# A change to a kernel

A Trainium2 kernel in raw Bass. Each change is traced through the code before it is run; then its result is given, and at the end why.

## The inputs

The reference program's inputs, by name, type and shape:

~~~text
L0_attn_x: float32 [4, 512, 256]
L0_attn_B: float32 [128, 256]
L0_attn_C: float32 [256, 128]
L0_attn_D: float32 [256]
L0_ffn_gate_w: float32 [8, 256]
L0_ffn_w1: float32 [8, 512, 256]
L0_ffn_w2: float32 [8, 256, 512]
L0_ffn_w3: float32 [8, 512, 256]
L0_c: float32 [4, 256]
L0_wmod: float32 [256, 1536]
~~~

## The kernel

This version passes the check below. Parts that the changes do not touch are left out, as marked.

~~~python
from contextlib import ExitStack
import concourse.bass as bass
from concourse import mybir
P = 128
BATCH, SEQ, D, NSTATE = 4, 512, 256, 128
E, I, TOPK = 8, 512, 2
TOKENS = BATCH * SEQ
TILES = TOKENS // P
PB = SEQ // P
KD = D // P
KI = I // P
SLOT_TILES = TOKENS * TOPK // P + E - 1
ALWAYS = TOKENS * TOPK // P + E // 2
W3 = KD * I
W2 = 2 * W3
WSTEP = W2 + KI * D
MROW = 3 * D
PIECES = 3
GROUPS = 4
ROWS = 4
EPS = 1e-5
JITTER2 = 0.02
FAR = -3.0e38
F32 = mybir.dt.float32
BF16 = mybir.dt.bfloat16
F16 = mybir.dt.float16
I32 = mybir.dt.int32
U32 = mybir.dt.uint32
ALU = mybir.AluOpType
ACT = mybir.ActivationFunctionType
AX_X = mybir.AxisListType.X
C_ID = 0
C_UP = C_ID + P
C_IOTA = C_UP + P
C_TOK = C_IOTA + P
C_TIE = C_TOK + 2 * TILES
C_TRASH = C_TIE + E
C_BEFORE = C_TRASH + 1
C_END = C_BEFORE + E * E
def build(nc, x_in, bT_in, c_in, dT_in, gw_in, w_in, cond_in, wmod_in, const_in, out):
    ctx = ExitStack()
    with ctx:
        def sb(name, cols, dt=F32):
            return ctx.enter_context(nc.sbuf_tensor(name, [P, cols], dt))
        def sem(name):
            return ctx.enter_context(nc.semaphore(name))
        h2_dram = nc.dram_tensor("h2_gb_rows", (TOKENS, 2 * D), F32, kind="Internal").ap()
        mod_dram = nc.dram_tensor("mod_rows", (BATCH, 3 * D), F32, kind="Internal").ap()
# ... lines 49 to 58 left out
        WC = KD * BATCH
# ... lines 60 to 74 left out
        var_eps2 = sb("var_eps2", PB)
        minus_mean2 = sb("minus_mean2", PB)
        rstd2 = sb("rstd2", PB)
        shift2 = sb("shift2", PB)
        minus_half = sb("minus_half", PB)
        work = sb("work", 4 * PB * D)
        xhat = work[:, 0:PB * D]
        xhat2 = [work[:, PB * D:2 * PB * D], sb("xhat2_odd", PB * D)]
        hT = work[:, 2 * PB * D:3 * PB * D]
        h2T = work[:, 3 * PB * D:4 * PB * D]
        c_scaled = xhat2[0]
        stateT = sb("stateT", SEQ)
        h2 = sb("h2", 2 * PB * D)
        R = PB * E
        TE = TILES * E
        NP = TOPK * TILES
        logit = sb("logit", 2 * TE)
        logit_abs = sb("logit_abs", TE)
        top = sb("top", NP)
        tie = sb("tie", TE)
        tie_max = sb("tie_max", TILES)
        pick = sb("pick", 2 * TE)
        below = sb("below", 2 * TE)
        scale = sb("scale", TE)
        keep = sb("keep", 2 * TE)
        expo = sb("expo", 2 * TE)
        expo_sum = sb("expo_sum", NP)
        gate = sb("gate", NP)
        both = sb("both", TE, BF16)
        upper_b = sb("upper_b", P, BF16)
        ones_b = sb("ones_b", P, BF16)
        slot_of = sb("slot_of", TE)
        slot_pick = sb("slot_pick", 2 * TE)
        slot = sb("slot", NP)
        slot_i = sb("slot_i", NP, I32)
        lo_i = sb("lo_i", NP, I32)
        hi_i = sb("hi_i", NP, I32)
        lo_h = sb("lo_h", NP, F16)
        lo_hot = attn_w[:, :].bitcast(F16)[:, 0:NP * P]
        cnt_i = sb("cnt_i", E, I32)
        tiles_i = sb("tiles_i", E, I32)
        tiles_of = sb("tiles_of", E)
        tiles_before = sb("tiles_before", E * E)
        first_slot = sb("first_slot", E)
        end_tile = sb("end_tile", E)
        hi_h = sb("hi_h", NP, F16)
        gate_hi = sb("gate_hi", NP, F16)
        gate_lo = sb("gate_lo", NP, F16)
        gate_rest = sb("gate_rest", NP)
        iota_h = sb("iota_h", P, F16)
        past = sb("past", SLOT_TILES * E)
        expert_f = sb("expert_f", SLOT_TILES)
        expert_off = sb("expert_off", SLOT_TILES, I32)
        load_need = sb("load_need", SLOT_TILES, I32)
        tiles_used = sb("tiles_used", 1, I32)
        warm_in = sb("warm_in", 512, BF16)
        HV = 3 * SLOT_TILES
        hi_hot = sb("hi_hot", NP * SLOT_TILES, F16)
        hi_val = wmod[:, :].bitcast(F16)[:, 0:NP * HV]
        slot_tab = sb("slot_tab", HV)
        slot_gate = sb("slot_gate", SLOT_TILES)
# ... lines 136 to 148 left out
        bank = [ctx.enter_context(nc.psum_tensor(f"bank{n}", [P, 512], F32)) for n in range(8)]
# ... lines 150 to 156 left out
        logit_ps = bank[7][:, 0:R]
        rank_ps = bank[2][:, 0:TE]
        count_ps = bank[7][:, 0:E]
        col_a_ps = bank[7]
# ... lines 161 to 197 left out
        rstd2_ready = sem("rstd2_ready")
        shift2_ready = sem("shift2_ready")
        xhat_ready = sem("xhat_ready")
        xhatT_ready = sem("xhatT_psum_ready")
        hT_ready = sem("hT_ready")
        state_ps_ready = sem("state_psum_ready")
        state_ready = sem("state_ready")
        attn_ready = sem("attn_psum_ready")
        x1_ready = sem("x1_ready")
        xhat2_ready = sem("xhat2_ready")
        h2_scaled = sem("h2_scaled")
        h2_ready = sem("h2_ready")
        h2T_ps_ready = sem("h2T_psum_ready")
        h2T_ready = sem("h2T_ready")
        logits_ready = sem("logits_psum_ready")
        logits_out = sem("logits_copied")
        h2_stored = [sem("h2_rows_stored_even"), sem("h2_rows_stored_odd")]
        gb_stored = sem("gb_rows_stored")
        x1_stored = sem("x1_stored_to_output")
        both_ready = sem("both_choices_ready")
        dve_done = sem("vector_step_done")
        below_ready = sem("distances_ready")
        expo_ready = sem("exponentials_ready")
        rank_ready = sem("ranks_psum_ready")
        count_ready = sem("expert_totals_ready")
        lo_hot_ready = sem("slot_in_tile_one_hots_ready")
        tok_vals_ready = sem("token_values_ready")
        table_ps_ready = sem("slot_table_psum_ready")
        from_ready = sem("rows_to_fetch_ready")
        table_ready = sem("slot_tables_ready")
        hots_ready = sem("slot_tile_one_hots_ready")
        gate_vals_ready = sem("gate_values_ready")
        idx_ready = sem("row_indices_copied")
        rows_loaded = [sem(f"rows_gathered{n}") for n in range(ROWS)]
        rowsT_ps_ready = sem("rowsT_psum_ready")
        rowsT_ready = sem("rowsT_ready")
        up1_ready = sem("up1_psum_ready")
        up3_ready = sem("up3_psum_ready")
        silu_ready = sem("silu_ready")
        act_ready = sem("act_ready")
        actT_ps_ready = sem("actT_psum_ready")
        actT_ready = sem("actT_ready")
        y_ready = sem("y_psum_ready")
        y_gated_ready = sem("y_gated_ready")
        y_added = sem("y_added_to_output")
        block = ctx.enter_context(nc.Block())
        UNROLL = 4
        LAST = ALWAYS - 1
        HEAD = 2 + (LAST - 2) % UNROLL
        assert UNROLL == ROWS and (LAST - HEAD) % UNROLL == 0
        MORE = range(ALWAYS, SLOT_TILES)
        def slots_used(engine):
            return engine.value_load(tiles_used[0:1, 0:1], min_val=0, max_val=SLOT_TILES)
        @block.sync
        def _(sp):
            def x_rows(ap, b, n):
                return ap[b * SEQ:(b + n) * SEQ, :].rearrange("(j p) d -> p j d", p=P)
            def tiles(t, b, n):
                return t[:, b * PB * D:(b + n) * PB * D].rearrange("p (j d) -> p j d", d=D)
            def load_piece(n):
                part = WSTEP // PIECES
                sp.dma_start(w[:, bass.ds(n * part, part)], w_in[:, bass.ds(n * part, part)]).then_inc(w_loaded, 16)
            half = KD * MROW
            sp.dma_start(cond[:, :], cond_in).then_inc(cond_loaded, 16)
# ... lines 262 to 273 left out
            sp.wait_ge(mod_stored, 16)
            sp.dma_start(mod_all[:, :], mod_dram.rearrange("(a b) c -> a (b c)", a=1).to_broadcast((P, BATCH * MROW)))\
                .then_inc(mod_spread, 16)
            sp.wait_ge(mod_spread, 16)
            with sp.Fori(0, BATCH) as b:
                sp.dma_start(h2_dram[bass.ds(b * SEQ, SEQ), D:2 * D].rearrange("(j p) d -> p j d", p=P),
                             mod_all[:, bass.ds(b * MROW + 2 * D, D)].unsqueeze(1).to_broadcast((P, PB, D)))\
                    .then_inc(gb_stored, 16)
            load_piece(0)
            with sp.Fori(0, BATCH // 2) as pair:
                for odd in range(2):
                    b = pair * 2 + odd
                    sp.wait_ge(x1_ready, 2 * b + 2)
                    sp.dma_start(out[bass.ds(b * SEQ, SEQ), :].rearrange("(j p) d -> p j d", p=P),
                                 x[:, bass.ds(b * (PB * D), PB * D)].rearrange("p (j d) -> p j d", d=D))\
                        .then_inc(x1_stored, 16)
                    sp.wait_ge(h2_ready, b + 1)
                    sp.dma_start(h2_dram[bass.ds(b * SEQ, SEQ), 0:D].rearrange("(j p) d -> p j d", p=P),
                                 h2[:, odd * PB * D:(odd + 1) * PB * D].rearrange("p (j d) -> p j d", d=D))\
                        .then_inc(h2_stored[odd], 16)
            with sp.Fori(1, PIECES * E) as n:
                sp.wait_ge(w_loaded, 16 * n)
                load_piece(n)
        NG = NP // GROUPS
        CHOICE_PARTS = ((0, TILES - PB), (TILES - PB, TILES))
        def by_tile(ap, g):
            return ap[:, g * NG:(g + 1) * NG].unsqueeze(2).to_broadcast((P, NG, SLOT_TILES))
        def tile_hots(g):
            return hi_hot[:, g * NG * SLOT_TILES:(g + 1) * NG * SLOT_TILES].rearrange("p (n s) -> p n s", s=SLOT_TILES)
        def tile_values(g, m):
            vals = hi_val[:, g * NG * HV:(g + 1) * NG * HV].rearrange("p (n v) -> p n v", v=HV)
            return vals[:, :, m * SLOT_TILES:(m + 1) * SLOT_TILES]
        @block.gpsimd
        def _(pool):
            pool.memset(warm_in[:, :], 1.0).then_inc(warm_set, 1)
            pool.memset(minus_half[:, :], -0.5).then_inc(consts_set, 1)
            pool.memset(ones_b[:, :], 1.0).then_inc(consts_set, 1)
            pool.wait_ge(consts_set, 2)
            def power1(b):
                pool.wait_ge(var_ready, b + 1)
                pool.tensor_tensor(rstd[:, :], var_eps[:, :], minus_half[:, :], ALU.pow).then_inc(rstd_ready, 1)
            def power2(b):
                pool.wait_ge(var2_ready, b + 1)
                if b:
                    pool.wait_ge(xhat2_ready, PB * b)
                pool.tensor_tensor(rstd2[:, :], var_eps2[:, :], minus_half[:, :], ALU.pow).then_inc(rstd2_ready, 1)
                pool.wait_ge(rstd2_ready, b + 1)
                pool.tensor_tensor(shift2[:, :], minus_mean2[:, :], rstd2[:, :], ALU.mult).then_inc(shift2_ready, 1)
            def row(b, m):
                return mod_all[:, b * MROW + m * D:b * MROW + (m + 1) * D].unsqueeze(1).to_broadcast((P, PB, D))
            def h2_tiles(b):
                return h2[:, (b % 2) * PB * D:(b % 2 + 1) * PB * D].rearrange("p (j d) -> p j d", d=D)
            def scale_h2(b):
                pool.wait_ge(xhat2_ready, PB * (b + 1))
                if b >= 2:
                    pool.wait_ge(h2_stored[b % 2], 16 * (b // 2))
                pool.tensor_tensor(h2_tiles(b), xhat2[b % 2].rearrange("p (j d) -> p j d", d=D), row(b, 1), ALU.mult)\
                    .then_inc(h2_scaled, 1)
            def shift_h2(b):
                pool.wait_ge(h2_scaled, b + 1)
                pool.tensor_tensor(h2_tiles(b), h2_tiles(b), row(b, 0), ALU.add).then_inc(h2_ready, 1)
            power1(0)
            power1(1)
            power1(2)
            power2(0)
            power1(3)
            pool.wait_ge(mod_spread, 16)
            scale_h2(0)
            power2(1)
            shift_h2(0)
            scale_h2(1)
            power2(2)
            shift_h2(1)
            power2(3)
            for b in (2, 3):
                scale_h2(b)
                shift_h2(b)
            for g in range(GROUPS):
                pool.wait_ge(hots_ready, g + 1)
                for m, val in enumerate((gate_hi, gate_lo)):
                    pool.tensor_tensor(tile_values(g, m + 1), tile_hots(g), by_tile(val, g), ALU.mult)\
                        .then_inc(gate_vals_ready, 1)
            copies = pool.alloc_register("index_copies")
            def copy_index(now, table, s, count):
                pool.tensor_copy(now, table[:, bass.ds(s, 1)]).then_inc(idx_ready, 1)
                if count is None:
                    pool.reg_add(copies, copies, 1)
                    count = copies
                pool.wait_ge(gb_stored, 16 * BATCH)
                pool.wait_ge(idx_ready, count)
            def fetch(s, h, count=None):
                copy_index(from_now[:, h:h + 1], row_from, s, count)
                pool.indirect_dma_start(rows[h], None, h2_dram,
                                        bass.IndirectOffsetOnAxis(ap=from_now[:, h:h + 1], axis=0))\
                    .then_inc(rows_loaded[h], 16)
            def add_back(s, count=None):
                pool.wait_ge(y_gated_ready, s + 1)
                copy_index(to_now[:, :], row_to, s, count)
                pool.indirect_dma_start(out, bass.IndirectOffsetOnAxis(ap=to_now[:, :], axis=0), y_gated,
                                        None, compute_op=ALU.add).then_inc(y_added, 16)
            pool.wait_ge(from_ready, 1)
            for odd in range(2):
# ... lines 376 to 397 left out
            def finish(s_now, last, copies_made):
                for s in range(s_now, last + 2):
                    if s + 2 <= last and last == LAST:
                        fetch(s + 2, (s + 2) % ROWS, copies_made + 1)
                        copies_made += 1
                    pool.wait_ge(y_added, 16 * (s - 1))
                    add_back(s - 1, copies_made + 1)
                    copies_made += 1
                pool.wait_ge(y_added, 16 * (last + 1))
                return copies_made
# ... lines 408 to 415 left out
        def _(act):
            act.wait_ge(cond_loaded, 16)
            act.activation(cond_silu[:, :], cond[:, :], ACT.Silu).then_inc(cond_done, 1)
            def modulate(b):
                for k in range(KD):
                    act.wait_ge(xhatT_ready, KD * b + k + 1)
                    act.activation(hT[:, k * SEQ:(k + 1) * SEQ], xhatT_ps[k][:, :], ACT.Identity,
                                   bias=mod_col[:, k * BATCH + b:k * BATCH + b + 1],
                                   scale=mod_col[:, WC + k * BATCH + b:WC + k * BATCH + b + 1]).then_inc(hT_ready, 1)
            def state(b):
                act.wait_ge(state_ps_ready, b + 1)
                act.activation(stateT[:, :], state_ps[:, :], ACT.Tanh).then_inc(state_ready, 1)
            def normalize2(b):
                act.wait_ge(shift2_ready, b + 1)
                if b >= 2:
                    act.wait_ge(h2_scaled, b - 1)
                    act.wait_ge(h2T_ps_ready, b - 1)
                for q in range(PB):
                    act.activation(xhat2[b % 2][:, q * D:(q + 1) * D], x[:, (b * PB + q) * D:(b * PB + q + 1) * D], ACT.Identity,
                                   bias=shift2[:, q:q + 1], scale=rstd2[:, q:q + 1]).then_inc(xhat2_ready, 1)
            def modulate2(b):
                for k in range(KD):
                    act.wait_ge(h2T_ps_ready, b + 1)
                    act.activation(h2T[:, k * SEQ:(k + 1) * SEQ], h2T_ps[k][:, :], ACT.Identity,
                                   bias=mod_col[:, 3 * WC + k * BATCH + b:3 * WC + k * BATCH + b + 1],
                                   scale=mod_col[:, 4 * WC + k * BATCH + b:4 * WC + k * BATCH + b + 1]).then_inc(h2T_ready, 1)
            act.wait_ge(row_a_ready, 1)
            act.activation(mod_row[0:BATCH, 2 * D:3 * D], row_a_ps[1][0:BATCH, 0:D], ACT.Copy).then_inc(row_a_done, 1)
            act.wait_ge(modcol_done, 1)
            modulate(0)
            def diagonals(b):
                for k in range(KD):
                    last = act.activation(diag[:, b * D + k * P:b * D + (k + 1) * P], ident, ACT.Copy,
                                          scale=ga_d[:, k * BATCH + b:k * BATCH + b + 1])
                last.then_inc(diag_ready, 1)
            def copy_c_ga(n):
                act.wait_ge(c_ga_ps_ready, n + 1)
                act.activation(c_ga[:, n * 512:(n + 1) * 512], c_ga_ps[n][:, :], ACT.Copy).then_inc(c_ga_ready, 1)
            act.wait_ge(const_loaded, 16)
            act.wait_ge(ga_d_ready, 1)
            diagonals(0)
            copy_c_ga(0)
            state(0)
            copy_c_ga(1)
            for b in range(1, BATCH):
                diagonals(b)
            for b in range(BATCH):
                if b + 1 < BATCH:
                    act.wait_ge(attn_ready, 2 * (b + 1))
                    modulate(b + 1)
                    state(b + 1)
                if b == 1:
                    act.wait_ge(modcol_done, 2)
                if b >= 2:
                    act.wait_ge(logits_ready, b - 1)
                if b >= 1:
                    modulate2(b - 1)
                normalize2(b)
            act.wait_ge(logits_ready, BATCH - 1)
            modulate2(BATCH - 1)
            for n, (j0, j1) in enumerate(CHOICE_PARTS):
                for c in range(TOPK):
                    cols = slice(c * TE + j0 * E, c * TE + j1 * E)
                    act.wait_ge(below_ready, TOPK * n + c + 1)
                    act.activation(expo[:, cols], below[:, cols], ACT.Exp, scale=-1.0).then_inc(expo_ready, 1)
            for g in range(GROUPS):
                act.wait_ge(hots_ready, g + 1)
                for n in range(NG):
                    act.activation(tile_values(g, 0)[:, n, :], tile_hots(g)[:, n, :], ACT.Copy,
                                   scale=const[:, C_TOK + g * NG + n:C_TOK + g * NG + n + 1]).then_inc(tok_vals_ready, 1)
            act.activation(cond_silu[:, :], cond[:, :], ACT.Silu)
            def copy_rowsT(s):
                act.wait_ge(rowsT_ps_ready, s + 1)
                act.activation(rowsT, rowsT_ps[:, 0:KD * P], ACT.Copy).then_inc(rowsT_ready, 1)
            act.wait_ge(table_ready, 1)
            used = slots_used(act)
            copy_rowsT(0)
            def tile(s, more=True):
                act.wait_ge(up1_ready, s + 1)
                act.activation(silu, up1_ps[:, :], ACT.Silu).then_inc(silu_ready, 1)
                if more:
                    copy_rowsT(s + 1)
                act.wait_ge(actT_ps_ready, s + 1)
                act.activation(actT, actT_ps[:, :], ACT.Copy).then_inc(actT_ready, 1)
            for s in range(HEAD):
                tile(s)
            with act.Fori(0, (LAST - HEAD) // UNROLL) as r:
                s0 = r * UNROLL + HEAD
                for u in range(UNROLL):
# ... lines 505 to 511 left out
        def _(pe):
            def transpose_xhat(b):
                pe.wait_ge(xhat_ready, b + 1)
                for k in range(KD):
                    for q in range(PB):
                        last = pe.transpose(xhatT_ps[k][:, q * P:(q + 1) * P],
                                            xhat[:, q * D + k * P:q * D + (k + 1) * P], ident)
                    last.then_inc(xhatT_ready, 1)
            def mod_rows(ps, half):
                for n, (col, width) in enumerate(((0, 512), (512, 256))):
                    for k in range(KD):
                        c0 = (half * KD + k) * MROW + col
                        last = pe.matmul(ps[n][0:BATCH, 0:width], cond_silu[:, k * BATCH:(k + 1) * BATCH],
                                         wmod[:, c0:c0 + width], start=(k == 0), stop=(k == KD - 1))
                return last
            def mod_columns(ps, ms):
                for n, m in enumerate(ms):
                    for c in range(KD):
                        last = pe.matmul(ps[:, n * WC + c * BATCH:n * WC + (c + 1) * BATCH],
                                         mod_row[0:BATCH, m * D + c * P:m * D + (c + 1) * P], ident[0:BATCH, 0:BATCH],
                                         start=True, stop=True)
                return last
            def keep_warm(n):
                for _ in range(n):
                    pe.matmul(warm_ps[:, :], warm_in[:, 0:P], warm_in[:, :], start=True, stop=True)
            def state_in(b):
                for k in range(KD):
                    pe.wait_ge(hT_ready, KD * b + k + 1)
                    last = pe.matmul(state_ps[:, :], bT[:, k * NSTATE:(k + 1) * NSTATE], hT[:, k * SEQ:(k + 1) * SEQ],
                                     start=(k == 0), stop=(k == KD - 1))
                last.then_inc(state_ps_ready, 1)
# ... lines 543 to 556 left out
            def transpose_xhat2(b):
                for q in range(PB):
                    pe.wait_ge(xhat2_ready, PB * b + q + 1)
                    for k in range(KD):
                        last = pe.transpose(h2T_ps[k][:, q * P:(q + 1) * P],
                                            xhat2[b % 2][:, q * D + k * P:q * D + (k + 1) * P], ident)
                last.then_inc(h2T_ps_ready, 1)
            def logits(b):
                pe.wait_ge(h2T_ready, KD * (b + 1))
                for q in range(PB):
                    for k in range(KD):
                        last = pe.matmul(logit_ps[:, q * E:(q + 1) * E],
                                         h2T[:, k * SEQ + q * P:k * SEQ + (q + 1) * P], gw[:, k * E:(k + 1) * E],
                                         start=(k == 0), stop=(k == KD - 1))
                last.then_inc(logits_ready, 1)
            pe.wait_ge(warm_set, 1)
            keep_warm(14)
            pe.wait_ge(cond_done, 1)
            pe.wait_ge(wmod_a_loaded, 16)
# ... lines 576 to 582 left out
            def transpose_c(n):
                pe.wait_ge(hT_ready, n + 1)
                pe.wait_ge(c_scaled_ready, n + 1)
                for i in range(4):
                    last = pe.transpose(c_ga_ps[n][:, i * P:(i + 1) * P], c_scaled[:, (4 * n + i) * P:(4 * n + i + 1) * P],
                                        ident)
                last.then_inc(c_ga_ps_ready, 1)
# ... lines 590 to 593 left out
            for b in range(BATCH):
# ... lines 595 to 615 left out
                if b >= 2:
                    logits(b - 2)
            keep_warm(6)
            pe.wait_ge(logits_out, BATCH - 2)
            logits(BATCH - 2)
            transpose_xhat2(BATCH - 1)
            keep_warm(5)
            pe.wait_ge(logits_out, BATCH - 1)
            logits(BATCH - 1)
            keep_warm(10)
            pe.wait_ge(both_ready, 2)
            for j in range(TILES):
                last = pe.matmul(count_ps, ones_b[:, :], both[:, j * E:(j + 1) * E],
                                 start=(j == 0), stop=(j == TILES - 1))
            last.then_inc(count_ready, 1)
            pe.matmul(rank_ps, upper_b[:, :], both[:, :], start=True, stop=False)
            for d in range(1, TILES):
                last = pe.matmul(rank_ps[:, d * E:TE], ones_b[:, :], both[:, 0:TE - d * E],
                                 start=False, stop=(d == TILES - 1))
            last.then_inc(rank_ready, 1)
            keep_warm(28)
            for g in range(GROUPS):
                pe.wait_ge(lo_hot_ready, g + 1)
                pe.wait_ge(tok_vals_ready, NG * (g + 1))
                pe.wait_ge(gate_vals_ready, 2 * (g + 1))
                for n in range(g * NG, (g + 1) * NG):
                    last = pe.matmul(tab_ps[:, 0:HV], lo_hot[:, n * P:(n + 1) * P], hi_val[:, n * HV:(n + 1) * HV],
                                     start=(n == 0), stop=(n == NP - 1))
                if g == GROUPS - 2:
                    keep_warm(3)
            last.then_inc(table_ps_ready, 1)
            keep_warm(22)
            def transpose_rows(s, h, count):
                pe.wait_ge(rows_loaded[h], count)
                for k in range(KD):
                    last = pe.transpose(rowsT_ps[:, k * P:(k + 1) * P], rows[h][:, k * P:(k + 1) * P], ident)
                last.then_inc(rowsT_ps_ready, 1)
            def weights_needed(s):
                return pe.value_load(load_need[0:1, bass.ds(s, 1)], min_val=16 * PIECES, max_val=16 * PIECES * E)
            def up(s, off, need):
                pe.wait_ge(rowsT_ready, s + 1)
                pe.wait_ge(w_loaded, need)
                for m, ps, done in ((0, up1_ps, up1_ready), (W3, up3_ps, up3_ready)):
                    for k in range(KD):
                        last = pe.matmul(ps[:, :], rowsT[:, k * P:(k + 1) * P], w[:, bass.ds(off + m + k * I, I)],
                                         start=(k == 0), stop=(k == KD - 1))
                    last.then_inc(done, 1)
            def down(s, off):
                pe.wait_ge(actT_ready, s + 1)
                for k in range(KI):
                    last = pe.matmul(y_ps[:, 0:D], actT[:, k * P:(k + 1) * P], w[:, bass.ds(off + W2 + k * D, D)],
                                     start=(k == 0), stop=(k == KI - 1))
                last.then_inc(y_ready, 1)
            def transpose_act(s):
                pe.wait_ge(act_ready, s + 1)
                for k in range(KI):
                    last = pe.transpose(actT_ps[:, k * P:(k + 1) * P], act_[:, k * P:(k + 1) * P], ident)
                last.then_inc(actT_ps_ready, 1)
            def weight_column(s):
                return pe.value_load(expert_off[0:1, bass.ds(s, 1)], min_val=0, max_val=(E - 1) * WSTEP)
            pe.wait_ge(table_ready, 1)
            transpose_rows(0, 0, 16)
            up(0, weight_column(0), weights_needed(0))
            def step(s, h, count, off, with_down=True):
                off = off + [weight_column(s + 1)]
                need = weights_needed(s + 1)
                transpose_rows(s + 1, h, count)
                if with_down:
                    down(s - 1, off[0])
                transpose_act(s)
                up(s + 1, off[2], need)
                return off[1:]
            off = [None, weight_column(0)]
            off = step(0, 1, 16, off, False)
            for s in range(1, HEAD):
                if s >= 2:
                    pe.wait_ge(y_gated_ready, s - 1)
                off = step(s, (s + 1) % ROWS, 16 * ((s + 1) // ROWS + 1), off)
            with pe.Fori(0, (LAST - HEAD) // UNROLL) as r:
                s0 = r * UNROLL + HEAD
                off = [weight_column(s0 - 1), weight_column(s0)]
                for u in range(UNROLL):
                    s = s0 + u
                    pe.wait_ge(y_gated_ready, s - 1)
                    off = step(s, (HEAD + u + 1) % ROWS, 16 * (r + (HEAD + u + 1) // ROWS + 1), off)
            def finish(last):
                pe.wait_ge(y_gated_ready, last - 1)
                down(last - 1, weight_column(last - 1))
                transpose_act(last)
                pe.wait_ge(y_gated_ready, last)
                down(last, weight_column(last))
            used = slots_used(pe)
            finish(LAST)
            with pe.If(used > ALWAYS):
                transpose_rows(ALWAYS, ALWAYS % ROWS, 16 * (ALWAYS // ROWS + 1))
                up(ALWAYS, weight_column(ALWAYS), weights_needed(ALWAYS))
                off = [None, weight_column(ALWAYS)]
                for s in MORE[:-1]:
                    pe.wait_ge(y_gated_ready, s - 1)
                    off = step(s, (s + 1) % ROWS, 16 * ((s + 1) // ROWS + 1), off, s > ALWAYS)
                finish(SLOT_TILES - 1)
        @block.vector
        def _(dve):
            steps = [0]
            def link(ins):
                ins.then_inc(dve_done, 1)
                steps[0] += 1
                dve.wait_ge(dve_done, steps[0])
            def x_tile(b, q):
                return x[:, (b * PB + q) * D:(b * PB + q + 1) * D]
            def moments(st, mv):
                for q in range(PB):
                    last = dve.bn_aggr(mv[:, q * 2:(q + 1) * 2], st[:, q * 6:(q + 1) * 6])
                link(last)
            def statistics(b):
                for q in range(PB):
                    last = dve.bn_stats(stats[:, q * 6:(q + 1) * 6], x_tile(b, q))
                link(last)
                moments(stats, mean_var)
                dve.tensor_scalar(var_eps[:, :], mean_var[:, 1:2 * PB:2], EPS, None, ALU.add).then_inc(var_ready, 1)
            def normalize(b):
                dve.wait_ge(rstd_ready, b + 1)
                if b:
                    dve.wait_ge(xhatT_ready, KD * b)
                for q in range(PB):
                    last = dve.tensor_scalar(xhat[:, q * D:(q + 1) * D], x_tile(b, q),
                                             mean_var[:, 2 * q:2 * q + 1], rstd[:, q:q + 1],
                                             ALU.subtract, ALU.mult)
                last.then_inc(xhat_ready, 1)
            def residual(b):
                for g in range(2):
                    dve.wait_ge(attn_ready, 2 * b + g + 1)
                    xs = x[:, (b * PB + 2 * g) * D:(b * PB + 2 * g + 2) * D]
                    dve.tensor_tensor(xs, attn_ps[g][:, :], xs, ALU.add).then_inc(x1_ready, 1)
                    dve.wait_ge(x1_ready, 2 * b + g + 1)
                    for q in (2 * g, 2 * g + 1):
# ... lines 752 to 754 left out
                if b:
                    dve.wait_ge(shift2_ready, b)
                dve.tensor_scalar(minus_mean2[:, :], mean_var2[:, 0:2 * PB:2], -1.0, None, ALU.mult)
                dve.tensor_scalar(var_eps2[:, :], mean_var2[:, 1:2 * PB:2], EPS, None, ALU.add).then_inc(var2_ready, 1)
            def copy_logits(b):
                dve.wait_ge(logits_ready, b + 1)
                dve.tensor_copy(logit[:, b * R:(b + 1) * R], logit_ps).then_inc(logits_out, 1)
            def clamp_gate(out_, in_, t_sign, t_abs):
                dve.tensor_scalar(t_sign, in_, 0.0, 2.0, ALU.is_ge, ALU.mult)
                link(dve.scalar_tensor_tensor(t_abs, in_, -1.0, in_, ALU.mult, ALU.max))
                link(dve.tensor_scalar(t_abs, t_abs, 0.25, None, ALU.max))
                return dve.scalar_tensor_tensor(out_, t_sign, -1.0, t_abs, ALU.add, ALU.mult)
            dve.wait_ge(x_first_loaded, 16)
            statistics(0)
            normalize(0)
            dve.wait_ge(row_a_ready, 1)
            dve.tensor_copy(mod_row[0:BATCH, 0:D], row_a_ps[0][0:BATCH, 0:D])
            dve.tensor_scalar(mod_row[0:BATCH, D:2 * D], row_a_ps[0][0:BATCH, D:2 * D], 1.0, None, ALU.add)\
                .then_inc(row_a_done, 1)
            dve.wait_ge(const_loaded, 16)
            dve.tensor_copy(upper_b[:, :], const[:, C_UP:C_UP + P])
            dve.tensor_copy(iota_h[:, :], const[:, C_IOTA:C_IOTA + P])
            dve.wait_ge(col_a_ready, 1)
            dve.tensor_copy(mod_col[:, 0:3 * WC], col_a_ps[:, 0:3 * WC]).then_inc(modcol_done, 1)
# ... lines 779 to 782 left out
            dve.tensor_tensor(ga_d[:, :].rearrange("p (k b) -> p k b", b=BATCH),
                              ga.rearrange("p (k b) -> p k b", b=BATCH),
                              dT[:, :].unsqueeze(2).to_broadcast((P, KD, BATCH)), ALU.mult).then_inc(ga_d_ready, 1)
            for b in range(BATCH):
                for k in range(KD):
                    last = dve.tensor_scalar(c_scaled[:, (b * KD + k) * P:(b * KD + k + 1) * P],
                                             c_nat[:, k * P:(k + 1) * P],
                                             mod_col[:, 2 * WC + k * BATCH + b:2 * WC + k * BATCH + b + 1], None, ALU.mult)
                if b % 2:
                    last.then_inc(c_scaled_ready, 1)
# ... lines 793 to 797 left out
            dve.tensor_copy(mod_row[0:BATCH, MROW:MROW + D], g0[0:BATCH, 0:D])
            dve.tensor_scalar(mod_row[0:BATCH, MROW + D:MROW + 2 * D], g0[0:BATCH, D:2 * D], 1.0, None, ALU.add)\
                .then_inc(row_b_done, 1)
            dve.tensor_copy(gb, g1[0:BATCH, 0:D]).then_inc(row_b_done, 1)
# ... lines 802 to 809 left out
            for b in range(1, BATCH):
# ... lines 811 to 815 left out
                if b >= 2:
                    copy_logits(b - 2)
            def je(ap):
                return ap.rearrange("p (j e) -> p j e", e=E)
            def part(t, c, j0, j1, width=E):
                return t[:, (c * TILES + j0) * width:(c * TILES + j1) * width]
            def choose(j0, j1):
                n = j1 - j0
                tie_w = const[:, C_TIE:C_TIE + E].unsqueeze(1).to_broadcast((P, n, E))
                ties = je(part(tie, 0, j0, j1))
                tie_top = part(tie_max, 0, j0, j1, 1)
                link(dve.scalar_tensor_tensor(part(logit_abs, 0, j0, j1), part(logit, 0, j0, j1), -1.0,
                                              part(logit, 0, j0, j1), ALU.mult, ALU.max))
                for c in range(TOPK):
                    score, picks = je(part(logit, c, j0, j1)), je(part(pick, c, j0, j1))
                    tops = part(top, c, j0, j1, 1)
                    link(dve.tensor_reduce(tops, score, AX_X, ALU.max))
                    link(dve.tensor_tensor(picks, score, tops.unsqueeze(2).to_broadcast((P, n, E)), ALU.is_equal))
                    link(dve.tensor_tensor(ties, picks, tie_w, ALU.mult))
                    link(dve.tensor_reduce(tie_top, ties, AX_X, ALU.max))
                    link(dve.tensor_tensor(picks, ties, tie_top.unsqueeze(2).to_broadcast((P, n, E)), ALU.is_equal))
                    if c == 0:
                        link(dve.scalar_tensor_tensor(je(part(logit, 1, j0, j1)), picks, FAR, score, ALU.mult, ALU.add))
                dve.tensor_tensor(part(both, 0, j0, j1), part(pick, 0, j0, j1), part(pick, 1, j0, j1), ALU.add)\
                    .then_inc(both_ready, 1)
            def thresholds(j0, j1, n_before):
                n = j1 - j0
                for c in range(TOPK):
                    tops = part(top, c, j0, j1, 1).unsqueeze(2).to_broadcast((P, n, E))
                    far, scales = je(part(below, c, j0, j1)), je(part(scale, 0, j0, j1))
                    dve.tensor_tensor(far, tops, je(part(logit, c, j0, j1)), ALU.subtract).then_inc(below_ready, 1)
                    link(dve.tensor_tensor(scales, je(part(logit_abs, 0, j0, j1)), tops, ALU.max))
                    dve.wait_ge(below_ready, n_before + c + 1)
                    link(dve.scalar_tensor_tensor(je(part(keep, c, j0, j1)), scales, JITTER2, far,
                                                  ALU.mult, ALU.is_ge))
            copy_logits(BATCH - 2)
            dve.wait_ge(logits_out, BATCH - 1)
            choose(*CHOICE_PARTS[0])
            thresholds(*CHOICE_PARTS[0], 0)
            copy_logits(BATCH - 1)
            dve.wait_ge(logits_out, BATCH)
            choose(*CHOICE_PARTS[1])
            thresholds(*CHOICE_PARTS[1], TOPK)
            dve.wait_ge(count_ready, 1)
            link(dve.tensor_scalar(cnt_i[:, :], count_ps, float(P - 1), None, ALU.add))
            link(dve.tensor_scalar(tiles_i[:, :], cnt_i[:, :], 7, None, ALU.arith_shift_right))
            link(dve.tensor_copy(tiles_of[:, :], tiles_i[:, :]))
            link(dve.tensor_tensor(je(tiles_before[:, :]), tiles_of[:, :].unsqueeze(1).to_broadcast((P, E, E)),
                                   je(const[:, C_BEFORE:C_BEFORE + E * E]), ALU.mult))
            link(dve.tensor_reduce(first_slot[:, :], je(tiles_before[:, :]), AX_X, ALU.add))
            dve.wait_ge(rank_ready, 1)
            link(dve.tensor_tensor(je(slot_of[:, :]), je(rank_ps), first_slot[:, :].unsqueeze(1).to_broadcast((P, TILES, E)),
                                   ALU.add))
            link(dve.tensor_tensor(slot_pick[:, :].rearrange("p (c r) -> p c r", r=TE),
                                   pick[:, :].rearrange("p (c r) -> p c r", r=TE),
                                   slot_of[:, :].unsqueeze(1).to_broadcast((P, TOPK, TE)), ALU.mult))
            link(dve.tensor_reduce(slot[:, :], je(slot_pick[:, :]), AX_X, ALU.add))
            link(dve.tensor_copy(slot_i[:, :], slot[:, :]))
            dve.tensor_scalar(lo_i[:, :], slot_i[:, :], P - 1, None, ALU.bitwise_and)
            link(dve.tensor_scalar(hi_i[:, :], slot_i[:, :], 7, None, ALU.arith_shift_right))
            dve.tensor_copy(lo_h[:, :], lo_i[:, :])
            dve.tensor_copy(hi_h[:, :], hi_i[:, :])
            dve.wait_ge(expo_ready, 2 * TOPK)
            link(dve.tensor_tensor(keep[:, :], keep[:, :], expo[:, :], ALU.mult))
            link(dve.tensor_reduce(expo_sum[:, :], je(keep[:, :]), AX_X, ALU.add))
            link(dve.reciprocal(gate[:, :], expo_sum[:, :]))
            link(dve.tensor_copy(gate_hi[:, :], gate[:, :]))
            link(dve.tensor_tensor(gate_rest[:, :], gate[:, :], gate_hi[:, :], ALU.subtract))
            link(dve.tensor_scalar(gate_lo[:, :], gate_rest[:, :], 2048.0, None, ALU.mult))
            for g in range(GROUPS):
                dve.tensor_tensor(tile_hots(g), iota_h[:, 0:SLOT_TILES].unsqueeze(1).to_broadcast((P, NG, SLOT_TILES)),
                                  by_tile(hi_h, g), ALU.is_equal).then_inc(hots_ready, 1)
                dve.tensor_tensor(lo_hot[:, g * NG * P:(g + 1) * NG * P].rearrange("p (n l) -> p n l", l=P),
                                  iota_h[:, :].unsqueeze(1).to_broadcast((P, NG, P)),
                                  lo_h[:, g * NG:(g + 1) * NG].unsqueeze(2).to_broadcast((P, NG, P)), ALU.is_equal)\
                    .then_inc(lo_hot_ready, 1)
            link(dve.tensor_scalar(end_tile[:, :], first_slot[:, :], 1.0 / P, None, ALU.mult))
            link(dve.tensor_tensor(end_tile[:, :], end_tile[:, :], tiles_of[:, :], ALU.add))
            iota = const[:, C_IOTA:C_IOTA + P]
            link(dve.tensor_tensor(past[0:1, :].rearrange("p (s e) -> p s e", e=E),
                                   iota[0:1, 0:SLOT_TILES].unsqueeze(2).to_broadcast((1, SLOT_TILES, E)),
                                   end_tile[0:1, :].unsqueeze(1).to_broadcast((1, SLOT_TILES, E)), ALU.is_ge))
            link(dve.tensor_reduce(expert_f[0:1, :], past[0:1, :].rearrange("p (s e) -> p s e", e=E), AX_X, ALU.add))
            link(dve.tensor_scalar(expert_f[0:1, :], expert_f[0:1, :], float(E - 1), None, ALU.min))
            dve.tensor_copy(tiles_used[0:1, :], end_tile[0:1, E - 1:E])
            dve.tensor_scalar(expert_off[0:1, :], expert_f[0:1, :], float(WSTEP), None, ALU.mult)
            dve.tensor_scalar(load_need[0:1, :], expert_f[0:1, :], 16.0 * PIECES, 16.0 * PIECES, ALU.mult, ALU.add)
            dve.wait_ge(table_ps_ready, 1)
            dve.tensor_scalar(row_from[:, :], tab_ps[:, 0:SLOT_TILES], -1.0, 0.0, ALU.add, ALU.max).then_inc(from_ready, 1)
            link(dve.tensor_copy(slot_tab[:, :], tab_ps[:, 0:HV]))
            token1 = slot_tab[:, 0:SLOT_TILES]
            link(dve.tensor_scalar(empty[:, :], token1, 0.0, const[:, C_TRASH:C_TRASH + 1], ALU.is_equal, ALU.mult))
            dve.scalar_tensor_tensor(row_to[:, :], token1, -1.0, empty[:, :], ALU.add, ALU.add)\
                .then_inc(table_ready, 1)
            link(dve.scalar_tensor_tensor(slot_gate[:, :], slot_tab[:, 2 * SLOT_TILES:3 * SLOT_TILES], 1.0 / 2048.0,
                                          slot_tab[:, SLOT_TILES:2 * SLOT_TILES], ALU.mult, ALU.add))
            def gate_up(s):
                dve.wait_ge(silu_ready, s + 1)
                dve.wait_ge(up3_ready, s + 1)
                dve.tensor_tensor(act_, silu, up3_ps[:, :], ALU.mult).then_inc(act_ready, 1)
            def gate_y(s, h, wait_added=True):
                dve.wait_ge(y_ready, s + 1)
                if wait_added:
                    dve.wait_ge(y_added, 16 * s)
                dve.scalar_tensor_tensor(y_gated, y_ps[:, 0:D], slot_gate[:, bass.ds(s, 1)], rows[h][:, D:2 * D],
                                         ALU.mult, ALU.mult).then_inc(y_gated_ready, 1)
            used = slots_used(dve)
            gate_up(0)
# ... lines 924 to 942 left out
def kernel(**inputs):
# ... lines 944 to 946 left out
    def rows_by_chunk(a):
        c = a.shape[0] // P
        return np.ascontiguousarray(a.reshape(c, P, -1).transpose(1, 0, 2).reshape(P, -1))
    def experts(a):
        t = a.transpose(0, 2, 1)
        e, n, m = t.shape
        return t.reshape(e, n // P, P, m).transpose(2, 0, 1, 3).reshape(P, e, -1)
# ... lines 954 to 958 left out
    const[:, C_TOK:C_TOK + 2 * TILES] = 1 + np.arange(P)[:, None] + P * np.tile(np.arange(TILES), 2)
# ... lines 960 to 974 left out
    aps = [nc.dram_tensor(n, a.shape, F32, kind="ExternalInput").ap() for n, a in feeds.items()]
    out = nc.dram_tensor("out", (TOKENS + P, D), F32, kind="ExternalOutput").ap()
# ... lines 977 to 980 left out
~~~

## The check

Each version is built for the chip and then run in the instruction-level simulator with its race detector on. The run must end, and the outputs must be finite and agree with the reference within bounds. A version can fail by a data race, a semaphore race, a deadlock, NaN or inf, wrong values, a read of memory that it has not written, or a refusal by the build. The simulator fills memory that was never written with NaN and refuses most reads of bytes that still belong to an earlier tile. The race detector takes semaphore waits and drains, with what follows from them, as order. Queue order serves between TensorE's matmuls and transposes, except in the row-tile case below; on another engine it does not order a compute instruction's write after an earlier compute instruction's read, whatever the distance. It also counts as data races, when nothing orders them, two engines on one PSUM bank and 32-partition quadrant, reads included; two matmuls from different row tiles of one tiling mode into one bank and quadrant; and two Pool instructions in which different Q7 cores both read or both write the same 16 partitions, the cores being counted from each operand's start partition. A wait on an engine's compute instruction covers its earlier compute instructions. Most reads of SBUF or PSUM bytes last written under another tensor's name are refused, padding included.

## Change 1, to the kernel above

~~~diff
--- before.py
+++ after.py
@@ -95,7 +95,7 @@
         tie_max = sb("tie_max", TILES)
         pick = sb("pick", 2 * TE)
         below = sb("below", 2 * TE)
-        scale = sb("scale", TE)
+        scale = sb("scale", 2 * TE)
         keep = sb("keep", 2 * TE)
         expo = sb("expo", 2 * TE)
         expo_sum = sb("expo_sum", NP)
@@ -109,7 +109,7 @@
         slot_i = sb("slot_i", NP, I32)
         lo_i = sb("lo_i", NP, I32)
         hi_i = sb("hi_i", NP, I32)
-        lo_h = sb("lo_h", NP, F16)
+        lo_f = sb("lo_f", NP)
         lo_hot = attn_w[:, :].bitcast(F16)[:, 0:NP * P]
         cnt_i = sb("cnt_i", E, I32)
         tiles_i = sb("tiles_i", E, I32)
@@ -218,6 +218,12 @@
         dve_done = sem("vector_step_done")
         below_ready = sem("distances_ready")
         expo_ready = sem("exponentials_ready")
+        keep_ready = sem("keep_masks_ready")
+        sum_step = sem("sums_of_exponentials_step")
+        gate_ready = sem("gates_ready")
+        gate_hi_ready = sem("gates_high_part_ready")
+        gate_rest_ready = sem("gates_rest_ready")
+        gate_lo_ready = sem("gates_low_part_ready")
         rank_ready = sem("ranks_psum_ready")
         count_ready = sem("expert_totals_ready")
         lo_hot_ready = sem("slot_in_tile_one_hots_ready")
@@ -295,6 +301,8 @@
                 sp.wait_ge(w_loaded, 16 * n)
                 load_piece(n)
         NG = NP // GROUPS
+        SUM_STEPS = 4
+        assert E == 1 << (SUM_STEPS - 1)
         CHOICE_PARTS = ((0, TILES - PB), (TILES - PB, TILES))
         def by_tile(ap, g):
             return ap[:, g * NG:(g + 1) * NG].unsqueeze(2).to_broadcast((P, NG, SLOT_TILES))
@@ -348,6 +356,18 @@
             for b in (2, 3):
                 scale_h2(b)
                 shift_h2(b)
+            pool.wait_ge(expo_ready, 2 * TOPK)
+            pool.wait_ge(keep_ready, 2 * TOPK)
+            pool.tensor_tensor(keep[:, :], keep[:, :], expo[:, :], ALU.mult).then_inc(sum_step, 1)
+            kept = keep[:, :].rearrange("p (n e) -> p n e", e=E)
+            for step in range(1, SUM_STEPS):
+                n = E >> step
+                pool.wait_ge(sum_step, step)
+                pool.tensor_tensor(kept[:, :, 0:n] if n > 1 else expo_sum[:, :].unsqueeze(2),
+                                   kept[:, :, 0:n], kept[:, :, n:2 * n], ALU.add).then_inc(sum_step, 1)
+            pool.wait_ge(gate_hi_ready, 1)
+            pool.tensor_tensor(gate_rest[:, :], gate[:, :], gate_hi[:, :], ALU.subtract).then_inc(gate_rest_ready, 1)
+            pool.wait_ge(gate_lo_ready, 1)
             for g in range(GROUPS):
                 pool.wait_ge(hots_ready, g + 1)
                 for m, val in enumerate((gate_hi, gate_lo)):
@@ -478,6 +498,10 @@
                     cols = slice(c * TE + j0 * E, c * TE + j1 * E)
                     act.wait_ge(below_ready, TOPK * n + c + 1)
                     act.activation(expo[:, cols], below[:, cols], ACT.Exp, scale=-1.0).then_inc(expo_ready, 1)
+            act.wait_ge(gate_ready, 1)
+            act.activation(gate_hi[:, :], gate[:, :], ACT.Copy).then_inc(gate_hi_ready, 1)
+            act.wait_ge(gate_rest_ready, 1)
+            act.activation(gate_lo[:, :], gate_rest[:, :], ACT.Copy, scale=2048.0).then_inc(gate_lo_ready, 1)
             for g in range(GROUPS):
                 act.wait_ge(hots_ready, g + 1)
                 for n in range(NG):
@@ -644,7 +668,7 @@
                 if g == GROUPS - 2:
                     keep_warm(3)
             last.then_inc(table_ps_ready, 1)
-            keep_warm(22)
+            keep_warm(19)
             def transpose_rows(s, h, count):
                 pe.wait_ge(rows_loaded[h], count)
                 for k in range(KD):
@@ -842,12 +866,12 @@
                 n = j1 - j0
                 for c in range(TOPK):
                     tops = part(top, c, j0, j1, 1).unsqueeze(2).to_broadcast((P, n, E))
-                    far, scales = je(part(below, c, j0, j1)), je(part(scale, 0, j0, j1))
+                    far, scales = je(part(below, c, j0, j1)), je(part(scale, c, j0, j1))
                     dve.tensor_tensor(far, tops, je(part(logit, c, j0, j1)), ALU.subtract).then_inc(below_ready, 1)
                     link(dve.tensor_tensor(scales, je(part(logit_abs, 0, j0, j1)), tops, ALU.max))
                     dve.wait_ge(below_ready, n_before + c + 1)
-                    link(dve.scalar_tensor_tensor(je(part(keep, c, j0, j1)), scales, JITTER2, far,
-                                                  ALU.mult, ALU.is_ge))
+                    dve.scalar_tensor_tensor(je(part(keep, c, j0, j1)), scales, JITTER2, far,
+                                             ALU.mult, ALU.is_ge).then_inc(keep_ready, 1)
             copy_logits(BATCH - 2)
             dve.wait_ge(logits_out, BATCH - 1)
             choose(*CHOICE_PARTS[0])
@@ -873,22 +897,17 @@
             link(dve.tensor_copy(slot_i[:, :], slot[:, :]))
             dve.tensor_scalar(lo_i[:, :], slot_i[:, :], P - 1, None, ALU.bitwise_and)
             link(dve.tensor_scalar(hi_i[:, :], slot_i[:, :], 7, None, ALU.arith_shift_right))
-            dve.tensor_copy(lo_h[:, :], lo_i[:, :])
-            dve.tensor_copy(hi_h[:, :], hi_i[:, :])
-            dve.wait_ge(expo_ready, 2 * TOPK)
-            link(dve.tensor_tensor(keep[:, :], keep[:, :], expo[:, :], ALU.mult))
-            link(dve.tensor_reduce(expo_sum[:, :], je(keep[:, :]), AX_X, ALU.add))
-            link(dve.reciprocal(gate[:, :], expo_sum[:, :]))
-            link(dve.tensor_copy(gate_hi[:, :], gate[:, :]))
-            link(dve.tensor_tensor(gate_rest[:, :], gate[:, :], gate_hi[:, :], ALU.subtract))
-            link(dve.tensor_scalar(gate_lo[:, :], gate_rest[:, :], 2048.0, None, ALU.mult))
+            dve.tensor_copy(lo_f[:, :], lo_i[:, :])
+            link(dve.tensor_copy(hi_h[:, :], hi_i[:, :]))
+            dve.wait_ge(sum_step, SUM_STEPS)
+            dve.reciprocal(gate[:, :], expo_sum[:, :]).then_inc(gate_ready, 1)
             for g in range(GROUPS):
                 dve.tensor_tensor(tile_hots(g), iota_h[:, 0:SLOT_TILES].unsqueeze(1).to_broadcast((P, NG, SLOT_TILES)),
                                   by_tile(hi_h, g), ALU.is_equal).then_inc(hots_ready, 1)
-                dve.tensor_tensor(lo_hot[:, g * NG * P:(g + 1) * NG * P].rearrange("p (n l) -> p n l", l=P),
-                                  iota_h[:, :].unsqueeze(1).to_broadcast((P, NG, P)),
-                                  lo_h[:, g * NG:(g + 1) * NG].unsqueeze(2).to_broadcast((P, NG, P)), ALU.is_equal)\
-                    .then_inc(lo_hot_ready, 1)
+                for n in range(g * NG, (g + 1) * NG):
+                    last = dve.tensor_scalar(lo_hot[:, n * P:(n + 1) * P], iota_h[:, :], lo_f[:, n:n + 1], None,
+                                             ALU.is_equal)
+                last.then_inc(lo_hot_ready, 1)
             link(dve.tensor_scalar(end_tile[:, :], first_slot[:, :], 1.0 / P, None, ALU.mult))
             link(dve.tensor_tensor(end_tile[:, :], end_tile[:, :], tiles_of[:, :], ALU.add))
             iota = const[:, C_IOTA:C_IOTA + P]
~~~

### Trace

1. Hunks in order.
- `scale` grows to 2*TE = 256 columns.
- `lo_h` (F16) becomes `lo_f` (F32, NP = 32 columns).
- Six new semaphores: `keep_ready`, `sum_step`, `gate_ready`, `gate_hi_ready`, `gate_rest_ready`, `gate_lo_ready`.
- `SUM_STEPS = 4`; the assert reads 8 == 1 << 3.
- Pool: `keep *= expo`, three halving adds ending in `expo_sum`, then `gate_rest`, then a wait on `gate_lo_ready`.
- ACT: `gate_hi` and `gate_lo` copies (F16 outputs).
- PE: `keep_warm(22)` becomes 19.
- DVE `thresholds`: `scale` is indexed by c; the `keep` write loses `link` and increments `keep_ready`.
- DVE tail: `lo_f`, a linked `hi_h` copy, a reciprocal after `sum_step`, and `lo_hot` by per-column `tensor_scalar`.

2. `thresholds` by hand. TILES = 16, TE = 128, CHOICE_PARTS = ((0,12),(12,16)). `part(scale, c, j0, j1)` gives columns 0:96 and 128:224 in the first call, 96:128 and 224:256 in the second. The four ranges are disjoint and lie inside 256. With the link gone from the `keep` write, is its read of `scales` overwritten by the next trip? Each range is written once, so it is not. The read follows the linked `max` write. `far` is covered by `dve.wait_ge(below_ready, n_before + c + 1)`, values 1, 2, 3, 4. `keep_ready` reaches 4.

3. What follows the unlinked `keep` write on DVE? After the first call come `copy_logits(3)` (writes `logit` 96:128) and `choose(12,16)`, which writes `logit_abs`, `top`, `pick`, `tie`, `tie_max`, `both` and the second half of `logit` in tiles 12 to 15. The `keep` instruction reads only `scale` and `below`, which none of those writes touch. `steps[0]` counts the links actually made, so `dve_done` stays consistent with fewer links.

4. Pool multiply. It waits `expo_ready >= 4` (ACT: 2 parts × 2 choices) and `keep_ready >= 4`. Both are final counts, each from a single engine. Together the four writes cover columns 0:256 of `keep` and `expo`. All operands are SBUF, F32, partitions 0 to 127, so each Q7 core stays on its own 16 partitions. The Trainium skill, "GPSIMD Engine Reference", warns that consecutive Pool instructions are no barrier between cores, so the waits inside the loop are checked next.

5. The halving loop, with `kept` of shape (128, 32, 8).
- step 1: n = 4, wait `sum_step >= 1`, `kept[0:4] += kept[4:8]`, count 2.
- step 2: n = 2, wait 2, `kept[0:2] += kept[2:4]`, count 3.
- step 3: n = 1, wait 3, `expo_sum` (128, 32, 1) = `kept[0:1] + kept[1:2]`, count 4.
Every step waits for the completion of the one before, which covers both the reads and the in-place writes. In steps 1 and 2 the output coincides exactly with the first input and is disjoint from the second. The result is the sum over 8 experts, as the removed `tensor_reduce` gave, in another fp32 order. After the sum, nothing reads `keep` again in the printed lines.

6. Does moving the multiply alter special values? `below` for c = 1 holds about 3e38 at the picked expert. `exp(-3e38)` is 0 and `keep` there is 0, so the product is 0. At the top expert `far` = 0 and `expo` = 1; these formulas are unchanged. The sum is therefore what the reciprocal received before.

7. The gate chain, link by link.
- DVE waits `sum_step >= 4`, writes `gate`, `gate_ready` = 1.
- ACT waits `gate_ready`, writes `gate_hi`, `gate_hi_ready` = 1.
- Pool waits `gate_hi_ready`, which follows from `gate_ready` and so covers both `gate` and `gate_hi`; it writes `gate_rest`.
- ACT waits `gate_rest_ready`, writes `gate_lo` = 2048 × rest.
- Pool waits `gate_lo_ready` before the `tile_values` products that read `gate_hi` and `gate_lo`.
Earlier, `hots_ready` carried that order; `pool.wait_ge(gate_lo_ready, 1)` now supplies it. A Copy with an immediate scale and an F16 SBUF output computes func(scale·in + bias) in fp32, per the Trainium skill, "ScalarE: Activation LUTs". The mixed F32 and F16 subtract runs on Pool's ordinary fp32 elementwise path. `gate_rest` is formed from the stored `gate_hi`, so hi + lo/2048 rebuilds the gate whichever way ACT rounds.

8. Is there a cycle? Pool reaches the new block after `shift_h2(3)`. That needs `xhat2_ready` 16, from ACT's `normalize2(3)` ahead of the exps, and `h2_stored[1]`, from SP after `h2_ready` 2. `keep_ready` 4 comes from DVE before `count_ready` is awaited, and `count_ready` and `rank_ready` need only `both_ready` 2. ACT runs the exps, then waits `gate_ready`; DVE's reciprocal needs `sum_step` 4, which needs only the exps and the masks. DVE's `hots_ready` increments do not wait on `gate_lo`. ACT reaches its `hots_ready` waits after `gate_lo`, which needs Pool's subtract, which needs `gate_hi`. Every wait is met by an increment that stands earlier in a chain with no loop back.

9. Removed waits on DVE. `dve.wait_ge(expo_ready, 2 * TOPK)` is gone. `sum_step >= 4` follows from Pool's wait on the same count, so the order after ACT's exps survives for later DVE writes. The removed links also ordered the `lo_h` and `hi_h` copies before the one-hot instructions. Now `link(dve.tensor_copy(hi_h...))` does so, and a wait on it covers the earlier `lo_f` copy. That matters: the race detector takes semaphore waits and drains as order; the stale pointer scalars that the Trainium skill, "VectorE: DVE Perf Modes", reports are between two consecutive DVE ops. `lo_i` is covered by the link on `hi_i`.

10. `lo_hot` loop. NG = 8. For g = 0, n runs 0..7 and columns 0:1024 are written; for g = 2, n is 16..23; for g = 3, n is 24..31, up to column 4096 = NP*P. Each instruction compares `iota_h` (F16, 128 wide, values 0..127) with the F32 pointer scalar `lo_f[:, n:n+1]`, written whole by the copy under that name; 0..127 are exact in both types. `last.then_inc(lo_hot_ready, 1)` fires once per group, and PE's wait g+1 covers the seven earlier writes. `lo_hot` aliases `attn_w`. Its earlier readers in attn are left out, but DVE has by then waited `attn_ready` up to 8 in `residual` and `rank_ready`, the same waits as before, at the same position.

11. Neighbours after the reciprocal on DVE: the `tile_hots` write and `lo_hot` writes touch neither `gate` nor `expo_sum`. `hi_val` is still written after `hots_ready` on ACT and Pool. The unwaited `cond_silu` activation still follows the `tok_vals` loop. `keep_warm(19)` only drops three dummy matmuls and carries no increment. SBUF growth is 512 + 64 bytes per partition; the total cannot be formed from the printed lines. No new PSUM access is added.

12. Weighing. No step found a missing order, an unmet count or an unwritten read. The riskiest new accesses are Pool's in-place halving of `keep`, closed by `pool.wait_ge(sum_step, step)`, and the pointer read of `lo_f`, closed by the link on the `hi_h` copy. What remains open is space and the number of semaphores, which sit partly in lines left out. The forecast is a pass.

Verdict before the run: it passes the check (chance of passing: 85 in 100).

### Result

The version passed the check.

## Why change 1 passed

A near version failed with a data race:

~~~text
RaceCondition: Single-core race (core 0)
WRITE(scale) without proper synchronization with prior op READ(scale) which is DVE instruction #145, but this WRITE is only synchronized with DVE instructions through #144.
Prior Instruction I-2483 : DVE TensorScalarPtr wait:S[distances_ready]>=1 out=[dt.float32@keep_set:[[256, 128], [1, 96]]] in=[dt.float32@scale_set:[[128, 128], [1, 96]], 0.02, dt.float32@below_set:[[256, 128], [1, 96]]] op0=AluOpType.mult reverse0=False op1=AluOpType.is_ge reverse1=False apply_transpose=False is_tensor_scalar_addr=False is_scalar_tensor_tensor=True is_tensor_tensor_scan=False negate_second_output=False  update:S[keep_masks_ready]++1
[cut]
~~~

From that version to this one:

~~~diff
--- before.py
+++ after.py
@@ -96,5 +96,5 @@
         pick = sb("pick", 2 * TE)
         below = sb("below", 2 * TE)
-        scale = sb("scale", TE)
+        scale = sb("scale", 2 * TE)
         keep = sb("keep", 2 * TE)
         expo = sb("expo", 2 * TE)
@@ -867,5 +867,5 @@
                 for c in range(TOPK):
                     tops = part(top, c, j0, j1, 1).unsqueeze(2).to_broadcast((P, n, E))
-                    far, scales = je(part(below, c, j0, j1)), je(part(scale, 0, j0, j1))
+                    far, scales = je(part(below, c, j0, j1)), je(part(scale, c, j0, j1))
                     dve.tensor_tensor(far, tops, je(part(logit, c, j0, j1)), ALU.subtract).then_inc(below_ready, 1)
                     link(dve.tensor_tensor(scales, je(part(logit_abs, 0, j0, j1)), tops, ALU.max))
~~~

The exposed place is `thresholds`, where the `keep` instruction lost its `link` and now only increments `keep_ready`, on which DVE does not wait. In the kernel before the change both choices shared `part(scale, 0, j0, j1)`. There the link on the `keep` instruction ordered its read of `scales` before the next trip's `ALU.max` write.

The deciding rule comes from the check and the message: on DVE, queue order does not order a write after an earlier read; a wait or a drain must. This version removes the reuse instead. `sb("scale", 2 * TE)` and `part(scale, c, j0, j1)` give columns 0:96, 128:224, 96:128 and 224:256, each written once and read after the linked write.

The near version kept `sb("scale", TE)` and index 0. Its message names I-2483, the `keep` instruction (update of `keep_masks_ready`, wait `distances_ready>=1`, so c = 0 of the first part), reading `scale_set:[[128, 128], [1, 96]]`: 96 columns of a 128-column row. The write is cut from the message; the only printed writer of `scale` is the `ALU.max` line, and only its c = 1 trip in the first part writes columns 0:96 again. That write is synchronized through #144, while the read is #145. The wait for `below_ready` 2, which would cover #145, comes after the write.

Either version on a chip: not run.

The trace in hindsight. Step 2 decided it: it asked whether the unlinked read of `scales` is overwritten by the next trip and closed this with four disjoint ranges, which recount correctly. Step 12 named Pool's halving and the `lo_f` read as riskiest, not `scale`, where the near version failed. Step 10 rested on left-out lines for the earlier readers of `attn_w`. Step 7 took the F16 Copy output and the mixed F32/F16 Pool subtract as legal from general descriptions. The result settles for the build and the simulator only: SBUF space (512 + 64 bytes more per partition), the six new semaphores, those operand types and the `lo_hot` alias.

To carry over. When a same-engine wait is taken off an instruction inside a loop, list the buffers it reads and check whether a later trip writes the same columns before another wait covers that read. Off TensorE, either such a wait, an explicit drain before the later write, or separate columns per trip must be present.
